# Extra GpSimd scratch work in the entry gather loop

A Trainium2 kernel in raw Bass, reviewed for correctness before it was run.

## The reference

~~~python
import numpy as np
import jax
import jax.numpy as jnp
def _softmax(x, axis=-1):
    return jax.nn.softmax(x, axis=axis)
def _gelu(x):
    return jax.nn.gelu(x, approximate=True)
def _silu(x):
    return jax.nn.silu(x)
def _sigmoid(x):
    return jax.nn.sigmoid(x)
def _layernorm(x, axis=-1, eps=1e-05):
    m = jnp.mean(x, axis=axis, keepdims=True)
    v = jnp.var(x, axis=axis, keepdims=True)
    return (x - m) / jnp.sqrt(v + eps)
def _scatter_add(tgt, idx, src, axis=0):
    return tgt.at[idx].add(src)
def _segment_sum(src, seg, n):
    return jax.ops.segment_sum(src, seg, n)
kernel_name = 'mk_gnn_ffn_d1_gnn_r8_b80fad'
def setup_inputs(seed: int=0):
    np.random.seed(seed)
    _w = jnp.asarray
    def _rec_inputs():
        import jax
        import jax.numpy as jnp
        _gk = jax.random.key(seed)
        x = -0.0003713 + 1 * jax.random.normal(jax.random.fold_in(_gk, 1), (6250, 256), jnp.float32)
        src = jax.random.randint(jax.random.fold_in(_gk, 2), (100000,), 0, 6250, jnp.int32)
        dst = jnp.minimum((6250 * jax.random.uniform(jax.random.fold_in(_gk, 3), (100000,)) ** 2.0).astype(jnp.int32), 49999)
        _o = jnp.argsort(dst, stable=True)
        src = src[_o]
        dst = dst[_o]
        return (x, src, dst)
    x, src, dst = _rec_inputs()
    def _L0_gnn_setup():
        import jax, jax.numpy as jnp
        import numpy as np
        N_NODES = 6250
        N_EDGES = 200000
        IN_FEATS = 256
        HIDDEN = 512
        OUT_FEATS = 256
        EPS = 0.0
        key = jax.random.key(seed)
        ks = jax.random.split(key, 6)
        x = jax.random.normal(ks[0], (N_NODES, IN_FEATS), dtype=jnp.float32)
        edge_row = jax.random.randint(ks[1], (N_EDGES,), 0, N_NODES, dtype=jnp.int32)
        edge_col = jax.random.randint(ks[2], (N_EDGES,), 0, N_NODES, dtype=jnp.int32)
        W1 = jax.random.uniform(ks[3], (IN_FEATS, HIDDEN), dtype=jnp.float32, minval=-1.0 / np.sqrt(IN_FEATS), maxval=1.0 / np.sqrt(IN_FEATS))
        b1 = jnp.zeros((HIDDEN,), dtype=jnp.float32)
        W2 = jax.random.uniform(ks[4], (HIDDEN, OUT_FEATS), dtype=jnp.float32, minval=-1.0 / np.sqrt(HIDDEN), maxval=1.0 / np.sqrt(HIDDEN))
        b2 = jnp.zeros((OUT_FEATS,), dtype=jnp.float32)
        return {'x': x, 'edge_row': edge_row, 'edge_col': edge_col, 'W1': W1, 'b1': b1, 'W2': W2, 'b2': b2}
    _L0_gnn_all = _L0_gnn_setup()
    _L0_gnn_in = {k: v for k, v in _L0_gnn_all.items() if k in ('W1', 'b1', 'W2', 'b2')}
    del _L0_gnn_all
    def _L0_ffn_setup():
        import jax, jax.numpy as jnp
        import numpy as np
        BN_EPS = 0.001
        def _bn(h, g, b, m, v):
            return g * (h - m) * jax.lax.rsqrt(v + BN_EPS) + b
        key = jax.random.key(seed)
        ks = jax.random.split(key, 8)
        B, F, Df = (256, 64, 256)
        E, H, D = (8, 256, 256)
        s1 = 1.0 / np.sqrt(Df)
        s2 = 1.0 / np.sqrt(H)
        return {'x': jax.random.normal(ks[0], (B, F, Df), jnp.float32), 'Wr': jax.random.normal(ks[1], (Df, E), jnp.float32) * s1, 'br': jnp.zeros((E,), jnp.float32), 'W1': jax.random.normal(ks[2], (E, Df, H), jnp.float32) * s1, 'b1': jnp.zeros((E, H), jnp.float32), 'g1': jnp.ones((E, H), jnp.float32), 'be1': jnp.zeros((E, H), jnp.float32), 'm1': jnp.zeros((E, H), jnp.float32), 'v1': jnp.ones((E, H), jnp.float32), 'W2': jax.random.normal(ks[3], (E, H, H), jnp.float32) * s2, 'b2': jnp.zeros((E, H), jnp.float32), 'g2': jnp.ones((E, H), jnp.float32), 'be2': jnp.zeros((E, H), jnp.float32), 'm2': jnp.zeros((E, H), jnp.float32), 'v2': jnp.ones((E, H), jnp.float32), 'Wo': jax.random.normal(ks[4], (E, H, D), jnp.float32) * s2, 'bo': jnp.zeros((E, D), jnp.float32)}
    _L0_ffn_all = _L0_ffn_setup()
    _L0_ffn_in = {k: v for k, v in _L0_ffn_all.items() if k in ('Wr', 'br', 'W1', 'b1', 'g1', 'be1', 'm1', 'v1', 'W2', 'b2', 'g2', 'be2', 'm2', 'v2', 'Wo', 'bo')}
    del _L0_ffn_all
    return {'x': x, 'src': src, 'dst': dst, 'L0_gnn_W1': _L0_gnn_in['W1'], 'L0_gnn_b1': _L0_gnn_in['b1'], 'L0_gnn_W2': _L0_gnn_in['W2'], 'L0_gnn_b2': _L0_gnn_in['b2'], 'L0_ffn_Wr': _L0_ffn_in['Wr'], 'L0_ffn_br': _L0_ffn_in['br'], 'L0_ffn_W1': _L0_ffn_in['W1'], 'L0_ffn_b1': _L0_ffn_in['b1'], 'L0_ffn_g1': _L0_ffn_in['g1'], 'L0_ffn_be1': _L0_ffn_in['be1'], 'L0_ffn_m1': _L0_ffn_in['m1'], 'L0_ffn_v1': _L0_ffn_in['v1'], 'L0_ffn_W2': _L0_ffn_in['W2'], 'L0_ffn_b2': _L0_ffn_in['b2'], 'L0_ffn_g2': _L0_ffn_in['g2'], 'L0_ffn_be2': _L0_ffn_in['be2'], 'L0_ffn_m2': _L0_ffn_in['m2'], 'L0_ffn_v2': _L0_ffn_in['v2'], 'L0_ffn_Wo': _L0_ffn_in['Wo'], 'L0_ffn_bo': _L0_ffn_in['bo']}
def reference(x, src, dst, L0_gnn_W1, L0_gnn_b1, L0_gnn_W2, L0_gnn_b2, L0_ffn_Wr, L0_ffn_br, L0_ffn_W1, L0_ffn_b1, L0_ffn_g1, L0_ffn_be1, L0_ffn_m1, L0_ffn_v1, L0_ffn_W2, L0_ffn_b2, L0_ffn_g2, L0_ffn_be2, L0_ffn_m2, L0_ffn_v2, L0_ffn_Wo, L0_ffn_bo):
    import jax
    import jax.numpy as jnp
    def _L0_gnn_ref(x, edge_row, edge_col, W1, b1, W2, b2):
        import jax, jax.numpy as jnp
        import numpy as np
        N_NODES = 6250
        N_EDGES = 200000
        IN_FEATS = 256
        HIDDEN = 512
        OUT_FEATS = 256
        EPS = 0.0
        agg = jax.ops.segment_sum(x[edge_col], edge_row, num_segments=N_NODES)
        h = agg + (1.0 + EPS) * x
        h = h @ W1 + b1
        out = h @ W2 + b2
        return out
    def _L0_ffn_ref(x, Wr, br, W1, b1, g1, be1, m1, v1, W2, b2, g2, be2, m2, v2, Wo, bo):
        import jax, jax.numpy as jnp
        import numpy as np
        BN_EPS = 0.001
        def _bn(h, g, b, m, v):
            return g * (h - m) * jax.lax.rsqrt(v + BN_EPS) + b
        feat = jnp.mean(x, axis=0)
        w = jax.nn.softmax(feat @ Wr + br, axis=-1)
        h = jnp.einsum('bfd,edh->bfeh', x, W1) + b1
        h = jax.nn.relu(_bn(h, g1, be1, m1, v1))
        h = jnp.einsum('bfeh,ehk->bfek', h, W2) + b2
        h = jax.nn.relu(_bn(h, g2, be2, m2, v2))
        y = jnp.einsum('bfeh,ehd->bfed', h, Wo) + bo
        return jnp.einsum('bfed,fe->bfd', y, w)
    x = x + _L0_gnn_ref(_layernorm(x, axis=-1), src, dst, L0_gnn_W1, L0_gnn_b1, L0_gnn_W2, L0_gnn_b2)
    x = x + _L0_ffn_ref(_layernorm(x, axis=-1)[None], L0_ffn_Wr, L0_ffn_br, L0_ffn_W1, L0_ffn_b1, L0_ffn_g1, L0_ffn_be1, L0_ffn_m1, L0_ffn_v1, L0_ffn_W2, L0_ffn_b2, L0_ffn_g2, L0_ffn_be2, L0_ffn_m2, L0_ffn_v2, L0_ffn_Wo, L0_ffn_bo)[0]
    return x
_drawn_inputs = setup_inputs
def setup_inputs(seed=0):
    import zlib
    import numpy as np
    out = dict(_drawn_inputs(seed))
    spreads = {'L0_gnn_b1': (0.0, 0.1),
     'L0_gnn_b2': (0.0, 0.1),
     'L0_ffn_br': (0.0, 0.398),
     'L0_ffn_b1': (0.0, 0.536),
     'L0_ffn_g1': (1.0, 0.2),
     'L0_ffn_be1': (0.0, 0.544),
     'L0_ffn_m1': (0.0, 0.526),
     'L0_ffn_v1': (1.0, 0.6),
     'L0_ffn_b2': (0.0, 0.381),
     'L0_ffn_g2': (1.0, 0.2),
     'L0_ffn_be2': (0.0, 0.4),
     'L0_ffn_m2': (0.0, 0.391),
     'L0_ffn_v2': (1.0, 0.6),
     'L0_ffn_bo': (0.0, 0.284)}
    factors = {}
    for name, (base, spread) in spreads.items():
        noise = np.random.default_rng([zlib.crc32(name.encode()), seed]).standard_normal(out[name].shape)
        drawn = base * np.exp(spread * noise) if base else spread * noise
        out[name] = jnp.asarray(drawn.astype(out[name].dtype))
    for name, factor in factors.items():
        out[name] = (out[name] * factor).astype(out[name].dtype)
    return out
~~~

## The kernel before

This version passed the check below.

Parts that the change does not touch are left out, as marked.

~~~python
import itertools
from contextlib import ExitStack
import concourse.bass as bass
from concourse import mybir
F32 = mybir.dt.float32
F16 = mybir.dt.float16
I32 = mybir.dt.int32
ALU = mybir.AluOpType
ACT = mybir.ActivationFunctionType
AX = mybir.AxisListType
ENG = mybir.EngineType
P = 128
N = 6250
D = 256
KD = D // P
HID = 512
KH = HID // P
E_EDGES = 100000
EX = 8
BINS = -(-N // P)
LAST = N - (BINS - 1) * P
NPAD = BINS * P
EP, EF = 125, 800
EDGE_ROWS = [(0, 112), (112, 13)]
SW = 1024
NBLK = SW // P
TILES = -(-E_EDGES // P)
BOUND = TILES + BINS - 1
GT = 4
GS = [1, 2, 3, 3] + [GT] * 7 + [3] * 4
G = len(GS)
FIRST = [sum(GS[:g]) for g in range(G + 1)]
NENT = BOUND
NPAIR = NENT // 2
HE = NENT // 2
EPC = 10
CHUNKS = NENT // EPC
RW = 12
assert FIRST[G] == BINS and NENT % 2 == 0 and NENT == EPC * CHUNKS
SLOTS = 18
RING = SLOTS // 2
TK_SLOT = (SLOTS * D - NENT) // D
RE = (NENT - SLOTS) // 2
# ... lines 44 to 89 left out
BITS = 13
MASK = (1 << BITS) - 1
KEYBASE = 0x20000000
PADKEY = KEYBASE | (MASK << BITS) | MASK
EPS_LN = 1e-5
EPS_BN = 1e-3
WS = 64.0
BN_NAMES = ["b1", "g1", "be1", "m1", "v1", "b2", "g2", "be2", "m2", "v2"]
def build(nc, x, src, dst, gW1, gb1, gW2, gb2, Wr, br, bn, W1, W2, Wo, bo, out):
    xn_dram = nc.dram_tensor("xn_hilo", (NPAD, 2 * D), F16, kind="Internal").ap()
    x_dram = nc.dram_tensor("x_whole_bins", (NPAD, D), F32, kind="Internal").ap()
    with ExitStack() as ctx:
        def sb(name, shape, dt):
            return ctx.enter_context(nc.sbuf_tensor(name, shape, dt))
        def ps(name, shape, dt=F32):
            return ctx.enter_context(nc.psum_tensor(name, shape, dt))
        def sem(name):
            return ctx.enter_context(nc.semaphore(name))
# ... lines 108 to 152 left out
        bolow = sb("bolow", [3 * EX, D], F32)
        junk = sb("junk", [P, EF], F16)
        cntb = sb("cntb", [P, BINS + 1], F32)
        cnt = sb("cnt", [P, BINS + 1], F32)
# ... lines 157 to 207 left out
        Pm = [h132[:, i * NENT:i * NENT + 2 * RE] for i in range(2)]
        PmA = junk[:].bitcast(F32)[:, 0:NBLK * SLOTS]
        xt32 = xt[:].rearrange("p a t d -> p (a t d)")
        nsx = xt32.bitcast(F16).rearrange("p (s d) -> p s d", s=8)
# ... lines 212 to 217 left out
        PA = ps("PA", [P, 2, 512])
        PB = ps("PB", [P, 2, 512])
        PT = ps("PT", [P, 2, 512])
        PN = ps("PN", [P, 2, D])
        PL = ps("PL", [P, 2, D])
        SHARED = (PN, PL, PT[:, 1, :].rearrange("p (a d) -> p a d", a=2))
        PQ = PT[:, 0, :]
# ... lines 225 to 231 left out
            "oh_ready", "select", "own", "nmr_ready", "max_ready", "bo_split", "ent_done", "acc_done",
            "xt_in0", "xt_in1", "xb_ready", "x2_ready", "sd_ready", "y_ready",
            "yT_done", "yhi_ready", "ylo_ready", "lg_done", "ex_ready", "w_ready", "wT_done", "wT_sb",
            "bo_done", "bo_added", "l1_done", "l2_done", "l3_done", "z1_ready", "z2_ready", "lo1_ready", "lo2_ready",
            "y3_added", "out0", "out1", "ord_ready", "mem0")}
        wst_in = [sem(f"wst_in{i}") for i in range(16)]
        gat = [sem(f"gathered{i}") for i in range(SLOTS)]
        plan = entry_plan()
        users = bank_users(plan)
        place_of = {u: i for i, u in enumerate(users)}
        third = {}
        for st in range(EX * G):
            for h in range(halves_of(st)):
                third[st, h] = len(third) + 1
        def loads_upto(g):
            return 16 * sum(GS[i] for i in range(g % 2, g + 1, 2))
        def all_thirds(x):
            return third[x, halves_of(x) - 1]
        def product(n):
            return PT[:, n % 2, :].rearrange("p (a d) -> p a d", a=2)
        def xT(n):
            if n < 3 * EX:
                return wsp32[n // EX][:, n % EX * 512:n % EX * 512 + 512].rearrange("p (k r) -> p k r", k=KD)
            return yt32[:, 1536:1536 + KD * P].rearrange("p (k r) -> p k r", k=KD)
        wst3 = zz[:].rearrange("p a b n -> p (a b n)").rearrange("p (s k n) -> p s k n", s=4, k=KD)
        wst2 = hs[:].rearrange("p a d -> p (a d)").rearrange("p (s k n) -> p s k n", s=2, k=KD)
        def place(n):
            if n >= W_FIRST:
                return 12 + (n - W_FIRST) % 4
            if n < 4:
                return n
            if n < 6:
                return 13 - n
            return (n - 6) % 8
        def stage(n):
            i = place(n)
            return (wst, wst1, wst2, wst3)[i // 4][:, i % 4, :, :]
        def uses(n):
            return sum(place(i) == place(n) for i in range(n + 1))
        def ahead(n):
            return max([i for i in range(n) if place(i) == place(n)], default=None)
        def turned(n):
            bank_ = PT[:, n % 2, :] if n < XHALF else PL[:].rearrange("p a d -> p (a d)")
            return bank_.rearrange("p (k r) -> p k r", k=KD)
        def by_pe(n):
            return n < W_SORT or n < W_FIRST and n % 2 == 1
        def place_by_pe(n):
            return sum(by_pe(i) for i in range(n + 1))
        def place_by_dve(n):
            return n + 1 - place_by_pe(n)
        def rest(n):
            i = place_by_pe(n) - 1
            return PA[:, i % 2, :].rearrange("p (a d) -> p a d", a=2)
        def twos(n):
            return range(2 * n, min(2 * n + 2, BINS))
        def bank(user):
            return SHARED[place_of[user] % len(SHARED)]
        turn_at = []
        block = ctx.enter_context(nc.Block())
        NW = 3 * EX + 1
        def piece(n):
            if n == 0:
                return Wr.rearrange("(k p) e -> p k e", p=P), EX, wrs[:, :, 0, :], wrs[:, :, 1, :]
            l, e = USED[n - 1]
            w = (W1, W2, Wo)[l]
            return w[e].rearrange("(k p) n -> p k n", p=P), D, wsp[l][:, e, :, 0, :], wsp[l][:, e, :, 1, :]
        @block.sync
        def _(sp):
            for r, n in EDGE_ROWS:
                sp.dma_start(edges[r:r + n, 0, :], src.rearrange("(p n) -> p n", p=EP)[r:r + n, :]).then_inc(
                    s["edges_in"], 16)
                sp.dma_start(edges[r:r + n, 1, :], dst.rearrange("(p n) -> p n", p=EP)[r:r + n, :]).then_inc(
                    s["edges_in"], 16)
            sp.wait_ge(s["mem0"], 1)
            for c in range(4):
                sp.dma_start(acc[:, 12 * c:12 * c + 12, :], x[12 * c * P:(12 * c + 12) * P, :].rearrange(
                    "(t p) d -> p t d", p=P)).then_inc(s["x_in"], 16)
            sp.dma_start(acc[0:LAST, BINS - 1, :], x[(BINS - 1) * P:N, :]).then_inc(s["x_in"], 16)
            sp.dma_start(gw1, gW1.rearrange("(k p) n -> p k n", p=P)).then_inc(s["gnnw_in"], 16)
            sp.dma_start(gw2, gW2.rearrange("(k p) n -> p k n", p=P)).then_inc(s["gnnw_in"], 16)
            for j, a in enumerate(bn):
                sp.dma_start(prm[:, j, :], a.rearrange("e (k p) -> (e k) p", p=P)).then_inc(s["small_in"], 16)
            for i in range(3):
                sp.dma_start(bosb[i * EX:(i + 1) * EX, :], bo).then_inc(s["small_in"], 16)
            sp.dma_start(br1[:], br.rearrange("(a n) -> a n", a=1)).then_inc(s["small_in"], 16)
            sp.dma_start(b2r[:], gb2.rearrange("(a n) -> a n", a=1)).then_inc(s["small_in"], 16)
            with nc.allow_non_contiguous_dma(reason="512 biases, once"):
                sp.dma_start(b1c[:], gb1.rearrange("(c p) -> p c", p=P)).then_inc(s["small_in"], 16)
            sp.wait_ge(s["x_in"], 16 * 5)
            for c in range(4):
                sp.dma_start(x_dram[12 * c * P:(12 * c + 12) * P, :].rearrange("(t p) d -> p t d", p=P),
                             acc[:, 12 * c:12 * c + 12, :]).then_inc(s["x_stored"], 16)
            sp.dma_start(x_dram[(BINS - 1) * P:NPAD, :], acc[:, BINS - 1, :]).then_inc(s["x_stored"], 16)
            def load_weights(pieces):
                for n in pieces:
                    w, width, _, _ = piece(n)
                    old = ahead(n)
                    if 8 <= place(n) < 12:
                        sp.wait_ge(s["turned"], 4 * 6 + 2)
                    elif place(n) >= 4 and old is None:
                        sp.wait_ge(s["sched_pe"], 6 + NBLK)
                    if old is not None:
                        sp.wait_ge(s["whi_ready"], old + 1)
                        if by_pe(old):
                            sp.wait_ge(s["wlo_ready"], place_by_pe(old))
                        else:
                            sp.wait_ge(s["wlo_dve"], place_by_dve(old))
                    sp.dma_start(stage(n)[:, :, 0:width], w).then_inc(wst_in[place(n)], 16)
            load_weights(range(4))
            for n in range(TWOS):
                w = len(twos(n))
                sp.wait_ge(s["xnhi_ready"], n + 1)
                sp.wait_ge(s["xnlo_ready"], n + 1)
                sp.dma_start(xn_dram[2 * n * P:(2 * n + w) * P, :].rearrange("(t p) d -> p t d", p=P),
                             nsx[:, 2 * (n % 4):2 * (n % 4) + w, :]).then_inc(s[f"nst_stored{n % 4}"], 16)
            load_weights(range(4, W_FIRST))
            sp.wait_ge(s["x_stored"], 16 * 5)
            sp.wait_ge(s["ord_ready"], 1)
            sp.wait_ge(s["prep_pe"], 3)
            for i in range(4):
                sp.wait_ge(s[f"nst_stored{i}"], 16 * ((TWOS - 1 - i) // 4 + 1))
            def load_x(g):
                _, b = nc.values_load_multi_w_load_instructions(
                    ordi[0:1, FIRST[g]:FIRST[g + 1]], engines=[ENG.SP], min_val=0, max_val=BINS - 1,
                    skip_runtime_bounds_check_because=IN_RANGE)
                for i in range(GS[g]):
                    sp.dma_start(xt[:, g % 2, i, :], x_dram[bass.ds(b[i] * P, P), :]).then_inc(s[f"xt_in{g % 2}"], 16)
            def store(g):
                _, b = nc.values_load_multi_w_load_instructions(
                    ordi[0:1, FIRST[g]:FIRST[g + 1]], engines=[ENG.SP], min_val=0, max_val=BINS - 1,
                    skip_runtime_bounds_check_because=IN_RANGE)
                sp.wait_ge(s["y3_added"], all_thirds(EX * g + EX - 1))
                for i in range(GS[g]):
                    sp.dma_start(out[bass.ds(b[i] * P, P), :], xt[:, g % 2, i, :]).then_inc(s[f"out{g % 2}"], 16)
            load_x(0)
            load_x(1)
            load_weights(range(W_FIRST, NW))
            for g in range(G):
                store(g)
                if g + 2 < G:
                    sp.wait_ge(s[f"out{g % 2}"], loads_upto(g))
                    load_x(g + 2)
            for g in (G - 2, G - 1):
                sp.wait_ge(s[f"out{g % 2}"], loads_upto(g))
        @block.gpsimd
        def _(pool):
            c = [0]
            def step(ins):
                c[0] += 1
                ins.then_inc(s["consts"], 1)
            pool.memset(acc[:, BINS - 1, :], 0.0).then_inc(s["mem0"], 1)
            step(pool.memset(ident[:], 0.0))
            step(pool.iota(pidx[:], pattern=[[0, 1]], base=0, channel_multiplier=1))
            step(pool.iota(iri[:], pattern=[[1, P]], base=0, channel_multiplier=0))
            step(pool.iota(pcoli[:], pattern=[[1, NBLK]], base=0, channel_multiplier=NBLK))
            step(pool.memset(ones[:], 1.0))
            step(pool.memset(epsln[:], EPS_LN))
            step(pool.memset(epsbn[:], EPS_BN))
            step(pool.memset(cnt[:], 0.0))
            step(pool.iota(cbi, pattern=[[P, BINS + 1]], base=0, channel_multiplier=0))
            step(pool.iota(iotk.bitcast(I32), pattern=[[1, NENT]], base=0, channel_multiplier=0))
            pool.wait_ge(s["consts"], 10)
            step(pool.affine_select(out=ident[:], in_=ident[:], compare_op=ALU.not_equal, fill=1.0, base=0,
                                    pattern=[[-1, P]], channel_multiplier=1))
            step(pool.tensor_copy(iota_row[:], iri[:]))
            step(pool.tensor_copy(pcol[:], pcoli[:]))
            step(pool.tensor_copy(bcol[:], pidx[:]))
            step(pool.tensor_copy(tk, iotk.bitcast(I32)))
            step(pool.tensor_copy(cbf, cbi))
            pool.wait_ge(s["consts"], 16)
            step(pool.tensor_copy(iotk, tk))
            step(pool.tensor_scalar(nid[:], ident[:], -1.0, None, ALU.mult))
            step(pool.tensor_scalar(wid[:], ident[:], WS, None, ALU.mult))
            step(pool.tensor_scalar(cntb[:], cbf, -1.0, 0.5, ALU.mult, ALU.add))
            step(pool.memset(negd[:], -1.0 / D))
            step(pool.tensor_scalar(cmat[:], ident[:], -1.0 / D, None, ALU.add))
            split = [0]
            def bias(ins):
                split[0] += 1
                ins.then_inc(s["bo_split"], 1)
                pool.wait_ge(s["bo_split"], split[0])
            high, low = nst[0:3 * EX, 2, 0:D], bolow[:]
            pool.wait_ge(s["small_in"], 16 * 16)
            bias(pool.tensor_scalar(lowrow[:, 1:2], bcol[0:3 * EX, :], 2 * EX - 0.5, None, ALU.is_gt))
            bias(pool.tensor_scalar(lowrow[:, 0:1], lowrow[:, 1:2], -1.0, 1.0, ALU.mult, ALU.add))
            bias(pool.tensor_copy(high, bosb[:]))
            bias(pool.tensor_tensor(low, bosb[:], high, ALU.subtract))
            bias(pool.tensor_scalar(low, low, lowrow[:, 1:2], None, ALU.mult))
            bias(pool.tensor_scalar(bosb[:], high, lowrow[:, 0:1], None, ALU.mult))
            bias(pool.tensor_tensor(bo3[:], bosb[:], low, ALU.add))
            for i in range(4):
                pool.wait_ge(s[f"nst_stored{i}"], 16 * ((TWOS - 1 - i) // 4 + 1))
            pool.wait_ge(s["first_ready"], 1)
            for k in range(NENT):
                if k == TK_SLOT or k == SLOTS:
                    pool.wait_ge(s["ord_ready"], 1)
                if k >= SLOTS and k % 2 == 0:
                    pool.wait_ge(s["ent_done"], k // 2 - RING + 1)
                pool.indirect_dma_start(gbuf[:, k % SLOTS, :], None, xn_dram,
                                        bass.IndirectOffsetOnAxis(dsti[:, k:k + 1], 0)).then_inc(gat[k % SLOTS], 16)
        @block.scalar
        def _(act):
            act.wait_ge(s["edges_in"], 32 * len(EDGE_ROWS))
            nc.scalar.activation(srcf[0:EP, :], edges[0:EP, 0, :], ACT.Copy).then_inc(s["srcf_ready"], 1)
            act.wait_ge(s["srcf_ready"], 1)
            act.wait_ge(s["consts"], 20)
            counted = iter(range(BINS + 1))
            def count(n):
                for b in itertools.islice(counted, n):
                    if b:
                        act.wait_ge(s["counted"], b)
                    nc.scalar.activation(junk[0:EP, :], srcf[0:EP, :], ACT.Sign, bias=cntb[0:EP, b:b + 1],
                                         accum_out=cnt[0:EP, b:b + 1]).then_inc(s["counted"], 1)
            def x_transposed(n):
                act.wait_ge(s["xT_done"], n + 1)
                r = len(twos(n)) * P
                nc.scalar.activation(xT(n), turned(n)[:, :, 0:r], ACT.Copy).then_inc(s["xT_sb"], 1)
            def prep(ins):
                ins.then_inc(s["prep_act"], 1)
            def squares(bins):
                for t in bins:
                    if t:
                        act.wait_ge(s["x_squared"], t)
                    nc.scalar.activation(junk2[:, 1, :], acc[:, t, :], ACT.Square, bias=nmean[:, t:t + 1],
                                         accum_out=sqs[:, t:t + 1]).then_inc(s["x_squared"], 1)
            def projected(n):
                act.wait_ge(s["proj_done"], n + 1)
                for i, t in enumerate(twos(n)):
                    nc.scalar.activation(acc[:, t, :], product(n)[:, i, :], ACT.Copy,
                                         scale=xrs[:, t:t + 1]).then_inc(s["acc_set"], 1)
                if n >= 4:
                    act.wait_ge(s[f"nst_stored{n % 4}"], 16 * (n // 4))
                act.wait_ge(s["acc_set"], twos(n)[-1] + 1)
                w = len(twos(n))
                nc.scalar.activation(nsx[:, 2 * (n % 4):2 * (n % 4) + w, 0:D], acc[:, 2 * n:2 * n + w, :],
                                     ACT.Copy).then_inc(s["xnhi_ready"], 1)
            def projected_low(n):
                act.wait_ge(s["xnd_done"], n + 1)
                w = len(twos(n))
                nc.scalar.activation(nsx[:, 2 * (n % 4):2 * (n % 4) + w, D:2 * D], PN[:, 0:w, :],
                                     ACT.Copy).then_inc(s["xnlo_ready"], 1)
            def weight_high(n):
                _, width, hi, _ = piece(n)
                act.wait_ge(wst_in[place(n)], 16 * uses(n))
                nc.scalar.activation(hi, stage(n)[:, :, 0:width], ACT.Copy, scale=WS).then_inc(s["whi_ready"], 1)
            def weight_low(n):
                _, width, _, lo = piece(n)
                act.wait_ge(s["wd_done"], place_by_pe(n))
                nc.scalar.activation(lo, rest(n)[:, :, 0:width], ACT.Copy).then_inc(s["wlo_ready"], 1)
            def summed(n):
                for t in twos(n):
                    if t > 2 * XHALF:
                        act.wait_ge(s["sum_done"], t - 2 * XHALF)
                    nc.scalar.activation(junk2[:, 0, :], acc[:, t, :], ACT.Copy,
                                         accum_out=sums[:, t:t + 1]).then_inc(s["sum_done"], 1)
            count(16)
            for n in range(XHALF):
                x_transposed(n)
                count(1 if n % 3 == 2 else 2)
            act.wait_ge(s["x_summed"], 1)
            nc.scalar.activation(nmean[:, 0:2 * XHALF], PL[:, 0, 0:2 * XHALF], ACT.Copy).then_inc(s["nmean_ready"], 1)
            act.wait_ge(s["small_in"], 16 * 16)
            for c in range(KH):
                prep(nc.scalar.activation(b1b[:, c, :], ones[:], ACT.Copy, scale=b1c[:, c:c + 1]))
            act.wait_ge(s["prep_pe"], 1)
            prep(nc.scalar.activation(w1T.rearrange("p c n -> p (c n)"), PT[:].rearrange("p a n -> p (a n)"), ACT.Copy))
            act.wait_ge(s["nmean_ready"], 1)
            squares(range(16))
            act.wait_ge(s["prep_pe"], 2)
            prep(nc.scalar.activation(W12[:], PN[:], ACT.Copy))
            prep(nc.scalar.activation(brb[:], PL[:, 1, 0:EX], ACT.Copy))
            nc.scalar.activation(b12[:], PL[:, 0, :], ACT.Copy).then_inc(s["b12_ready"], 1)
            squares(range(16, 2 * XHALF))
            act.wait_ge(s["x_squared"], 2 * XHALF)
            nc.scalar.activation(xsd[:, 0:2 * XHALF], sqs[:, 0:2 * XHALF], ACT.Sqrt, bias=epsln[:],
                                 scale=1.0 / D).then_inc(s["xsd_ready"], 1)
            for l in range(2):
                nc.scalar.activation(prw[:, l, 0, :], prm[:, 5 * l + 4, :], ACT.Sqrt,
                                     bias=epsbn[0:2 * EX, :]).then_inc(s["bn_sqrt"], 1)
            count(4)
            for n in range(XHALF, TWOS):
                x_transposed(n)
                summed(n)
                if n == XHALF + 3:
                    act.wait_ge(s["prep_pe"], 3)
                    prep(nc.scalar.activation(W12[:], PN[:], ACT.Copy))
                if n == 19:
                    count(6)
                if n == 20:
                    count(4)
            assert next(counted, None) is None
            act.wait_ge(s["sum_done"], BINS - 2 * XHALF)
            nc.scalar.activation(nmean[:, 2 * XHALF:], sums[:, 2 * XHALF:], ACT.Copy,
                                 scale=-1.0 / D).then_inc(s["nmean_ready"], 1)
            act.wait_ge(s["nmean_ready"], 2)
            act.wait_ge(s["x_stored"], 16 * 5)
            act.wait_ge(s["xrs_ready"], 1)
            rest_squares = iter(range(2 * XHALF, BINS))
            for n in range(TWOS):
                if n == XHALF:
                    act.wait_ge(s["xrs_ready"], 2)
                projected(n)
                if n:
                    projected_low(n - 1)
                if n == 1:
                    act.wait_ge(s["prep_pe"], 4)
                    for l in range(2):
                        prep(nc.scalar.activation(bns[:, l, :], PL[:, 1, 32 * l:32 * l + 16], ACT.Copy))
                        prep(nc.scalar.activation(bnt[:, l, :], PL[:, 1, 32 * l + 16:32 * l + 32], ACT.Copy))
                if n < 9:
                    squares(itertools.islice(rest_squares, 3))
                if n == 8:
                    act.wait_ge(s["x_squared"], BINS)
                    nc.scalar.activation(xsd[:, 2 * XHALF:], sqs[:, 2 * XHALF:], ACT.Sqrt, bias=epsln[:],
                                         scale=1.0 / D).then_inc(s["xsd_ready"], 1)
            projected_low(TWOS - 1)
            assert next(rest_squares, None) is None
            def deviation(g):
                act.wait_ge(s["var_ready"], g + 1)
                nc.scalar.activation(sd[:, 0:GS[g]], mv[:, 0:GS[g], 1], ACT.Sqrt, bias=epsln[:]).then_inc(s["sd_ready"], 1)
            def normalise(g):
                act.wait_ge(s["nmr_ready"], g + 1)
                if g:
                    act.wait_ge(s["yT_done"], halves_upto(g, -1))
                for i in range(GS[g]):
                    nc.scalar.activation(hs[:, i, :], xt[:, g % 2, i, :], ACT.Identity, bias=nmr[:, i:i + 1],
                                         scale=rstd[:, i:i + 1]).then_inc(s["y_ready"], 1)
            weight_high(0)
            for n in range(1, W_SORT):
                weight_high(n)
                weight_low(n - 1)
            weight_low(W_SORT - 1)
            lows = iter([n for n in range(W_SORT, W_FIRST) if by_pe(n)])
            for n in range(W_SORT, W_FIRST):
                weight_high(n)
                if n == W_NEXT:
                    weight_low(next(lows))
                if n >= W_NEXT and n % 2 == 0:
                    weight_low(next(lows))
            for n in lows:
                weight_low(n)
            deviation(0)
            normalise(0)
            def y_high(g, half):
                w = len(bins_of(g, half)) * P
                act.wait_ge(s["yT_done"], halves_upto(g, half))
                nc.scalar.activation(yT[:, g % 2, 0, :, 2 * half * P:2 * half * P + w], PQk[:, :, 0:w],
                                     ACT.Copy).then_inc(s["yhi_ready"], 1)
            def exps(g):
                act.wait_ge(s["max_ready"], g + 1)
                for i in range(GS[g]):
                    nc.scalar.activation(ew[:, i, :], lg[:, i, :], ACT.Exp, bias=nmx[:, i:i + 1],
                                         accum_out=es[:, i:i + 1]).then_inc(s["ex_ready"], 1)
            def weights_T(g):
                act.wait_ge(s["wT_done"], g + 1)
                nc.scalar.activation(wT[:, 0:GS[g] * P], PQ[0:3 * EX, 0:GS[g] * P], ACT.Copy).then_inc(s["wT_sb"], 1)
            def z1(x, h):
                e, w = x % EX, GS[x // EX] * P
                act.wait_ge(s["l1_done"], 2 * x + h + 1)
                if x >= 2:
                    act.wait_ge(s["l2_done"], 2 * x - 2)
                sc, sh = bns[:, 0, 2 * e + h:2 * e + h + 1], bnt[:, 0, 2 * e + h:2 * e + h + 1]
                nc.scalar.activation(h1[:, e % 2, 0, h, 0:w], PA[:, h, 0:w], ACT.Relu, bias=sh, scale=sc)
                nc.scalar.activation(PA[:, h, 0:w], PA[:, h, 0:w], ACT.Relu, bias=sh,
                                     scale=sc).then_inc(s["z1_ready"], 1)
            def z2(x, h):
                e, w = x % EX, GS[x // EX] * P
                act.wait_ge(s["l2_done"], 2 * x + h + 1)
                if x >= 2:
                    act.wait_ge(s["l3_done"], all_thirds(x - 2))
                sc, sh = bns[:, 1, 2 * e + h:2 * e + h + 1], bnt[:, 1, 2 * e + h:2 * e + h + 1]
                nc.scalar.activation(h2[:, e % 2, 0, h, 0:w], PB[:, h, 0:w], ACT.Relu, bias=sh, scale=sc)
                nc.scalar.activation(PB[:, h, 0:w], PB[:, h, 0:w], ACT.Relu, bias=sh,
                                     scale=sc).then_inc(s["z2_ready"], 1)
            for half in range(nhalf(0)):
                y_high(0, half)
            exps(0)
            for h in range(2):
                z1(0, h)
            for x in range(EX * G):
                g, e = divmod(x, EX)
                after = g + 1 < G
                two = after and nhalf(g + 1) == 2
                if after and e == 6:
                    y_high(g + 1, 0)
                if x + 1 < EX * G:
                    z1(x + 1, 0)
                if after and e == 5:
                    deviation(g + 1)
                if x + 1 < EX * G:
                    z1(x + 1, 1)
                if e == 1:
                    weights_T(g)
                z2(x, 0)
                if two and e == 6:
                    y_high(g + 1, 1)
                if after and e == 5:
                    normalise(g + 1)
                z2(x, 1)
                if after and e == 7:
                    exps(g + 1)
# ... lines 633 to 635 left out
        def _(dve):
            V = nc.vector
# ... lines 638 to 930 left out
            def shift(g):
                T = GS[g]
# ... lines 933 to 942 left out
            def maxima(g):
                T = GS[g]
# ... lines 945 to 950 left out
            def router(g):
                T = GS[g]
# ... lines 953 to 956 left out
            def router_parts(g):
                T = GS[g]
# ... lines 959 to 1086 left out
        def _(pe):
            T_ = nc.tensor
# ... lines 1089 to 1414 left out
IN_RANGE = ("a bin is a sum of at most BINS - 1 ones of the schedule's masks, or the place of the one in a row "
            "of a permutation matrix, whatever the edges are")
PRO_PAIRS = 13
DUE = 5
BIAS_AT = 3
XRS_AT = {2: 8, 4: 2}
W_SORT = 4
W_NEXT = 9
PRO_AT = {"bias": 8, "rows": 8, "shift": 9, "y_T": 10, "y_low": 11}
PLACES = {0: (), 1: (2,), 2: (0, 3), 3: (0, 2, 4), 4: (0, 1, 2, 4), 5: (0, 1, 2, 3, 4)}
SCHED_B = 11
SCHED_M = SCHED_B + 9
SCHED_T = SCHED_M + 5
W_FIRST = 16
W_LATE = {0: range(16, 19), 1: range(19, 21), 2: range(21, 23), 3: range(23, 25)}
USED = sorted(itertools.product(range(3), range(EX)), key=lambda w: (w[1] + w[0] - 1, w[0]))
XHALF = 12
TWOS = (BINS + 1) // 2
# ... lines 1433 to 1441 left out
WARM_GAP = 10
WARM_N = 10
PASSES = [(0, 0), (0, 1), (1, 0)]
LOCAL_CUR = 56 % 2
TILE_LOG = 7
SORTED_IN = (56 + 28 + 70 - TILE_LOG) % 2
def kernel(**inputs):
# ... lines 1449 to 1457 left out
    for name in names:
        a = _np.ascontiguousarray(inputs[name])
        arrays[f"in_{name}"] = a
        aps[name] = nc.dram_tensor(f"in_{name}", a.shape, _mybir.dt.from_np(a.dtype), kind="ExternalInput").ap()
    out = nc.dram_tensor("out_0", (NPAD, D), _mybir.dt.float32, kind="ExternalOutput").ap()
# ... lines 1463 to 1466 left out
~~~

## The change

The GpSimd gather loop issues one indirect DMA per schedule entry into an 18-slot ring. This version puts a 256-column fill of the `junk` scratch tile behind every gather once the ring is being reused. That adds a fixed amount of Pool work and SBUF write traffic between successive descriptor generations. The filled columns lie outside the part of `junk` that holds `PmA`, so the results should stay the same.

~~~diff
--- before.py
+++ after.py
@@ -428,8 +428,10 @@
                 if k >= SLOTS and k % 2 == 0:
                     pool.wait_ge(s["ent_done"], k // 2 - RING + 1)
                 pool.indirect_dma_start(gbuf[:, k % SLOTS, :], None, xn_dram,
                                         bass.IndirectOffsetOnAxis(dsti[:, k:k + 1], 0)).then_inc(gat[k % SLOTS], 16)
+                if k >= SLOTS:
+                    pool.memset(junk[:, 400:656], 0.0)
         @block.scalar
         def _(act):
             act.wait_ge(s["edges_in"], 32 * len(EDGE_ROWS))
             nc.scalar.activation(srcf[0:EP, :], edges[0:EP, 0, :], ACT.Copy).then_inc(s["srcf_ready"], 1)
~~~

## The check

The check is the build for the chip, then a run in the instruction-level simulator with its race detector on. The run must end, and the outputs must be finite and agree with the reference within bounds. The ways it can end:

A. it passes
B. a data race: two accesses to the same memory (SBUF, PSUM or DRAM) that nothing orders, a PSUM bank conflict among them
C. a semaphore race: a wait that different increments can meet, or an increment or clear that is not ordered with a wait and can change what the wait sees
D. deadlock or hang: instructions wait on each other for ever, whether the build finds the cycle, the simulator stops, or the run times out
E. NaN or inf turns up in an output or on the way
F. wrong values: finite, but they differ from the reference by more than the check allows
G. a read of memory that was never written or still holds another tile's data, or an access out of bounds
H. the build refuses the kernel: no space, an operand or instruction that the hardware rules do not allow, or a check of the builder such as low-precision accumulation
I. the chip stops the program with an error

## The review, before the run

**Sizes.** `TILES` = 782 and `BINS` = 49, so `NENT` = 782 + 49 − 1 = 830. With `SLOTS` = 18, the guard `if k >= SLOTS` lets the new instruction run for k = 18 to 829, which is 812 times. Each run writes `junk[:, 400:656]`, fp16 columns 400 to 655, bytes 800 to 1311 of a 1600-byte row. The slice is in bounds, the dtype is legal, and GpSimd may write SBUF.

**Against `PmA`.** `PmA = junk[:].bitcast(F32)[:, 0:NBLK * SLOTS]` covers 8 × 18 = 144 fp32 values, bytes 0 to 575. The two ranges are disjoint.

**Against the ScalarE counts.** `count` writes `junk[0:EP, :]`, all 800 columns, so it does overlap the fill. All 50 counts come before the projection phase. They feed the schedule, and Pool passes `pool.wait_ge(s["ord_ready"], 1)` at k == `SLOTS` before the first fill. The fill is therefore ordered after them, provided the hidden schedule code waits for the final `counted` value. It has to, because it reads `cnt`.

**Against the gathers.** `gbuf`, `dsti` and `xn_dram` are different tensors. Slot reuse is still guarded by `pool.wait_ge(s["ent_done"], k // 2 - RING + 1)`. At k = 18 this asks for 1, and at k = 828 for 406. These counts are unchanged.

**Against itself.** This is the doubtful place. All 812 fills write the same bytes, none carries a `then_inc`, and Pool never waits for one to finish.
- At k = 18 Pool waits, issues the DMA and fills. At k = 19, which is odd, there is no wait at all: it issues the DMA and fills the same columns again.
- On even k the wait is on `ent_done`, which follows consumption of gathered slots and says nothing about the previous fill.
- The DMA in between increments `gat[k % SLOTS]`, which reports the DMA's own completion and not the fill's.
- So nothing but program order stands between consecutive writes.

The rest of the kernel shows how the checker treats this.
- `count` has `act.wait_ge(s["counted"], b)` before every activation but the first. The accumulator columns differ per `b`, and `srcf` and `cntb` are only read. The only memory one count shares with the next as a destination is `junk[0:EP, :]`, so that wait exists purely for write after write on one engine.
- `squares` waits on `x_squared` before rewriting `junk2[:, 1, :]`, and `summed` waits on `sum_done` before rewriting `junk2[:, 0, :]`. The two even use separate halves, although both run on ScalarE.
- On Pool, the `bias` helper waits after every instruction, so Pool is not treated as completing one instruction before starting the next.
- `z1` reads `PA` and then overwrites it with no wait, and the check let that pair pass. That does not cover two writes.

The Trainium skill's GPSIMD Engine Reference says that completion gates whatever waits on the instruction's semaphore and does not hold back the next Pool instruction. On the chip each core writes the same zeros to its own partitions in order, so the values would probably be harmless. The race detector judges ordering and not values.

**Other suspicions closed.**
- Deadlock: the fill waits for nothing and signals nothing. It only delays Pool, and the ring tolerates late gathers.
- Semaphore race: no increment or wait was added.
- Values and NaN: within the code shown, no reader touches columns 400 to 655 after the counts, and the fill writes finite zeros.
- Build: the shape is plain, no PSUM is involved and no space is added.
- DVE sharing the SBUF port with Pool affects timing only.

**Least trusted place:** `pool.memset(junk[:, 400:656], 0.0)` at k = 19 against the same line at k = 18. A pass needs a detector that accepts same-engine, same-range writes in program order, and the `counted`, `x_squared` and `sum_done` waits argue against that.

Chances: A 27%, B 66%, C 1%, D 2%, E 0.5%, F 1%, G 1%, H 1%, I 0.5%.

Forecast: B

## The result

The version failed with a data race.

~~~text
RaceCondition: Single-core race (core 0)
WRITE(junk) without proper synchronization with prior op WRITE(junk) which is Pool instruction #55, but this WRITE is only synchronized with Pool instructions through #35.
Prior Instruction I-1276 :  PL Memset out=[dt.float16@junk_set+400:[[800, 128], [1, 256]]] mode=Const constant=0 
Current Instruction I-1280 :  PL Memset out=[dt.float16@junk_set+400:[[800, 128], [1, 256]]] mode=Const constant=0 
~~~

## The repair

A later version passed the same check. Against the failing version:

~~~diff
--- before.py
+++ after.py
@@ -227,19 +227,19 @@
             "edges_in", "x_in", "gnnw_in", "small_in", "consts", "keys", "sorted_step", "turned", "diag",
             "srcf_ready", "counted", "xT_done", "xT_sb", "x_summed", "sum_done", "nmean_ready", "x_squared", "var_ready", "xsd_ready",
             "xrs_ready", "x_stored", "proj_done", "acc_set", "xnhi_ready", "xnd_done", "wd_done", "xnlo_ready", "wlo_dve", "nst_stored0", "nst_stored1",
             "nst_stored2", "nst_stored3", "whi_ready", "wlo_ready",
             "prep_pe", "prep_dve", "prep_act", "firsts", "first_ready", "prep_own", "bn_sqrt", "sched_dve", "sched_pe", "b12_ready",
             "oh_ready", "select", "own", "nmr_ready", "max_ready", "bo_split", "ent_done", "acc_done",
             "xt_in0", "xt_in1", "xb_ready", "x2_ready", "sd_ready", "y_ready",
             "yT_done", "yhi_ready", "ylo_ready", "lg_done", "ex_ready", "w_ready", "wT_done", "wT_sb",
             "bo_done", "bo_added", "l1_done", "l2_done", "l3_done", "z1_ready", "z2_ready", "lo1_ready", "lo2_ready",
-            "y3_added", "out0", "out1", "ord_ready", "mem0")}
+            "y3_added", "paced", "out0", "out1", "ord_ready", "mem0")}
         wst_in = [sem(f"wst_in{i}") for i in range(16)]
         gat = [sem(f"gathered{i}") for i in range(SLOTS)]
         plan = entry_plan()
         users = bank_users(plan)
         place_of = {u: i for i, u in enumerate(users)}
         third = {}
         for st in range(EX * G):
             for h in range(halves_of(st)):
                 third[st, h] = len(third) + 1
@@ -421,22 +421,23 @@
             bias(pool.tensor_tensor(bo3[:], bosb[:], low, ALU.add))
             for i in range(4):
                 pool.wait_ge(s[f"nst_stored{i}"], 16 * ((TWOS - 1 - i) // 4 + 1))
             pool.wait_ge(s["first_ready"], 1)
             for k in range(NENT):
                 if k == TK_SLOT or k == SLOTS:
                     pool.wait_ge(s["ord_ready"], 1)
                 if k >= SLOTS and k % 2 == 0:
                     pool.wait_ge(s["ent_done"], k // 2 - RING + 1)
+                if k > SLOTS:
+                    pool.memset(junk[:, 400:656], 0.0).then_inc(s["paced"], 1)
+                    pool.wait_ge(s["paced"], k - SLOTS)
                 pool.indirect_dma_start(gbuf[:, k % SLOTS, :], None, xn_dram,
                                         bass.IndirectOffsetOnAxis(dsti[:, k:k + 1], 0)).then_inc(gat[k % SLOTS], 16)
-                if k >= SLOTS:
-                    pool.memset(junk[:, 400:656], 0.0)
         @block.scalar
         def _(act):
             act.wait_ge(s["edges_in"], 32 * len(EDGE_ROWS))
             nc.scalar.activation(srcf[0:EP, :], edges[0:EP, 0, :], ACT.Copy).then_inc(s["srcf_ready"], 1)
             act.wait_ge(s["srcf_ready"], 1)
             act.wait_ge(s["consts"], 20)
             counted = iter(range(BINS + 1))
             def count(n):
                 for b in itertools.islice(counted, n):
~~~

## Which parts matter

Each of these was run through the same check:

- only the part of the repair at lines 236 to 236 (from `"y3_added", "out0", "out1", "ord_ready", "mem0")}`) of the failing version: failed with a data race, as before

## Why

**The fault.** The added lines are `if k >= SLOTS:` and `pool.memset(junk[:, 400:656], 0.0)`. From k = 18 to k = 829 that is 812 fills of the same bytes of `junk`. None has a `then_inc`.

**What stands between two fills.** On the first two trips:

1. At k = 18 Pool passes `pool.wait_ge(s["ord_ready"], 1)` and `pool.wait_ge(s["ent_done"], k // 2 - RING + 1)`, which asks for 1. It issues the gather and the fill.
2. At k = 19 no condition holds: 19 is neither `TK_SLOT` nor `SLOTS`, and it is odd. Pool issues the gather and the fill with no wait.

On even trips the wait on `ent_done` concerns consumed gather slots. The gather increments `gat[k % SLOTS]` for its own transfer. Neither reports that the previous fill has ended, so only program order on Pool separates the two writes, and the checker does not accept that.

**The message.** Both instructions named are the same `PL Memset` of `junk` at offset 400, width 256. The tool says the second is synchronized with Pool "through #35", while the first is #55. The gap of 20 equals 19 gathers (k = 0 to 18) plus one fill, if each gather counts as one Pool instruction. On that reading #35 is the last `bias` operation, after which Pool waits for `bo_split`, and #55 is the fill of k = 18. The visible Pool code has 30 instructions up to that `bias` operation, so five in the absolute numbering are not accounted for. The gap fits; the absolute numbers rest on something not shown.

**The repair.** Two lines carry it:

- `pool.memset(junk[:, 400:656], 0.0).then_inc(s["paced"], 1)`
- `pool.wait_ge(s["paced"], k - SLOTS)`

The loop now fills for k = 19 to 829, which is 811 fills. At k = 19 the count reaches 1 and the wait asks for 1; at k = 829 both are 811. Each fill has completed before Pool goes on, so the next cannot overlap it. This is a real ordering and not a silencing of the checker.

The declaration of `"paced"` is needed for those lines to build, but does nothing alone: the run with only that line failed with a data race as before.

Changing `k >= SLOTS` to `k > SLOTS` drops one fill and makes `k - SLOTS` the right count. Moving the fill ahead of the gather makes the wait hold that gather back. Neither should be needed to remove the race: keeping the fill where it was, with the increment and `pool.wait_ge(s["paced"], k - SLOTS + 1)` behind it, should also pass (not run).

**Not settled.** No run separates the increment and wait from the move or from the changed condition. The difference of four between I-1276 and I-1280 is not explained by the code shown.

## On a chip

Probably only the checker objects. The Trainium skill's GPSIMD Engine Reference says that each Q7 core serves its own 16 partitions and goes to its share of the next instruction after finishing its share of the last, so two fills of the same zeros should leave the same bytes, and no reader of those columns after the counts appears in the code shown. This is an inference from that page and the code; no chip run is shown.

## The review in hindsight

The forecast was right, and the pair it named fits the message: the review named the fill at k = 19 against the same line at k = 18. The deciding step was to ask what each available wait reports. It found that "On even k the wait is on `ent_done`, which follows consumption of gathered slots and says nothing about the previous fill", and that `gat` reports only the DMA.

It then used the passing code as evidence of what the checker demands. `act.wait_ge(s["counted"], b)` guards a scratch destination that is rewritten on one engine, and the `bias` helper waits after each Pool instruction passed to it. It also kept harmlessness of the values apart from ordering, which is why identical zeros did not lead it to forecast a pass.

No real flaw affects the outcome. The remark that `z1` reads `PA` and then overwrites it with no wait was rightly not stretched to two writes.

## What to carry to other kernels

When scratch work is added inside a loop, check the new instruction against its own next trip as well as against other users of the buffer. For this checker, program order on Pool alone did not order two writes to the same bytes, even with identical values; look for a completion increment on the first and a wait on it before the second. A wait that happens to lie between them counts only if it implies, directly or through a chain, that the first instruction has completed: here neither the gather's semaphore nor `ent_done` did. Declaring a semaphore orders nothing until an instruction increments it and another waits for it.
